# A change to a kernel

A Trainium2 kernel in raw Bass for eight cores. Each change is traced through the code before it is run; then its result is given, and at the end why.

## The inputs

From the reference program:

~~~python
kernel_name = 'mk_recurrent_d1_jaxref_2048_9d3a5e'
def setup_inputs(seed: int = 0):
    np.random.seed(seed)
    _w = jnp.asarray
    def _L0_attn_setup():
        import jax, jax.numpy as jnp
        import numpy as np
        D_HEAD = 64
        WINDOW = 64
        ROPE_BASE = 10000.0
        def _rope(x):
            L, d = (x.shape[-2], x.shape[-1])
            half = d // 2
            inv_freq = 1.0 / ROPE_BASE ** (jnp.arange(half, dtype=jnp.float32) / half)
            ang = jnp.arange(L, dtype=jnp.float32)[:, None] * inv_freq
            cos, sin = (jnp.cos(ang), jnp.sin(ang))
            x1, x2 = (x[..., :half], x[..., half:])
            return jnp.concatenate([x1 * cos - x2 * sin, x1 * sin + x2 * cos], axis=-1)
        key = jax.random.key(seed)
        ks = jax.random.split(key, 4)
        B, L, D, H = (4, 2048, 2048, 2048)
        nh = H // D_HEAD
        S = 16
        u = jax.random.normal(ks[0], (B, L, D), jnp.float32)
        Wqkv = jax.random.normal(ks[1], (3 * H, D), jnp.float32) / np.sqrt(D)
        bqkv = jnp.zeros((3 * H,), jnp.float32)
        Wo = jax.random.normal(ks[2], (D, H), jnp.float32) / np.sqrt(H)
        bo = jnp.zeros((D,), jnp.float32)
        sinks = jax.random.normal(ks[3], (nh, S, D_HEAD), jnp.float32) / np.sqrt(D_HEAD)
        return {'u': u, 'Wqkv': Wqkv, 'bqkv': bqkv, 'Wo': Wo, 'bo': bo, 'sinks': sinks}
    _L0_attn_in = _L0_attn_setup()
    def _L0_ffn_setup():
        import jax, jax.numpy as jnp
        import numpy as np
        HIDDEN = 2048
        INTER = 8192
        BATCH, LOCAL_SEQ = (2, 4096)
        key = jax.random.key(seed)
        k1, k2, k3 = jax.random.split(key, 3)
        h_shard = jax.random.normal(k1, (BATCH, LOCAL_SEQ, HIDDEN), dtype=jnp.float32)
        w_gate_up = jax.random.normal(k2, (2 * INTER, HIDDEN), dtype=jnp.float32) * 0.02
        w_down = jax.random.normal(k3, (HIDDEN, INTER), dtype=jnp.float32) * 0.02
        return {'h_shard': h_shard, 'w_gate_up': w_gate_up, 'w_down': w_down}
    _L0_ffn_in = _L0_ffn_setup()
    _d = {
        "L0_attn_u": _L0_attn_in["u"],
        "L0_attn_Wqkv": _L0_attn_in["Wqkv"],
        "L0_attn_bqkv": _L0_attn_in["bqkv"],
        "L0_attn_Wo": _L0_attn_in["Wo"],
        "L0_attn_bo": _L0_attn_in["bo"],
        "L0_attn_sinks": _L0_attn_in["sinks"],
        "L0_ffn_w_gate_up": _L0_ffn_in["w_gate_up"],
        "L0_ffn_w_down": _L0_ffn_in["w_down"],
    }
    _x0 = _d["L0_attn_u"]
    _d["L0_attn_u"] = jax.random.normal(jax.random.fold_in(jax.random.key(seed), 1), (2, 4096, 2048), dtype=_x0.dtype)
    del _x0
    return _d
~~~

## The kernel

This version passes the check below. Parts that the changes do not touch are left out, as marked.

~~~python
import numpy as np
from contextlib import ExitStack
import concourse.bass as bass
import concourse.mybir as mybir
from concourse.bass_utils import run_bass_kernel_spmd
F32 = mybir.dt.float32
BF16 = mybir.dt.bfloat16
AF = mybir.ActivationFunctionType
OP = mybir.AluOpType
B, L, D = 2, 4096, 2048
NCORE = 8
TOK = 1024
HALO = 64
EXT = TOK + 2 * HALO
NT = EXT // 128
DH, NH, NS = 64, 32, 16
NG = 8
NCH = 64
NEG = -1.0e30
BIG = 3.0e38
SW = 272
NSLOT_RING = 6
LO_CH = 26
CHUNKS = [1, 3, 3, 3, 3, 3, 3, 3, 4, 38]
NPT = 128
LAG = 4
def chunk_base(st):
    return sum(CHUNKS[:st])
def stage_units(st):
    out = []
    ch = list(range(chunk_base(st), chunk_base(st + 1)))
    def chunk():
        if ch:
            c = ch.pop(0)
            out.extend([("g", c, 0), ("g", c, 1), ("u", c, 0), ("u", c, 1)])
    if st == 0:
        for tt in range(NT):
            out.extend([("v", 0, tt), ("v", 1, tt)])
    if st < NG:
        out.extend([("q", st, i) for i in range(4)])
        chunk()
        out.extend([("k", st, i) for i in range(6)])
        chunk()
        if st >= 2:
            out.extend([("v", st, tt) for tt in range(NT)])
    while ch:
        chunk()
    return out
WEIGHT = {"q": 8, "k": 6, "v": 4, "g": 8, "u": 8}
NST = len(CHUNKS)
def steps_of(st):
    if st < 1 or st > NG:
        return 0, 0
    return 16 * (st - 1), 16 * st + (LAG if st == NG else 0)
def steps_after(st, k):
    lo, hi = steps_of(st)
    us = stage_units(st)
    tot = sum(WEIGHT[u[0]] for u in us)
    before = sum(WEIGHT[u[0]] for u in us[:k])
    upto = before + WEIGHT[us[k][0]]
    return range(lo + before * (hi - lo) // tot, lo + upto * (hi - lo) // tot)
def unit_table():
    idx = {}
    for st in range(NST):
        for u in stage_units(st):
            idx[u] = len(idx)
    return idx
UNIT = unit_table()
NU = len(UNIT)
def slot_list():
    slots, end = [], []
    for st in range(NST):
        for kind, x, i in stage_units(st):
            if kind == "v" and i == 0:
                for part in range(2):
                    slots.append(("v", x, part))
                    end.append(UNIT[("v", x, NT - 1)] + 1)
            elif kind == "q" and i % 2 == 0:
                slots.append(("q", x, i // 2))
                end.append(UNIT[("q", x, i + 1)] + 1)
            elif kind == "k" and i % 3 == 0:
                slots.append(("k", x, i // 3))
                end.append(UNIT[("k", x, i + 2)] + 1)
            elif kind in ("g", "u") and i == 0:
                slots.append((kind, x, 0))
                end.append(UNIT[(kind, x, 1)] + 1)
# ... lines 87 to 93 left out
SLOTS, SLOT_END = slot_list()
SLOT = {s: i for i, s in enumerate(SLOTS)}
NSLOT = len(SLOTS)
Q_RANGE = [(0, 512), (512, 512)]
K_RANGE = [(0, 384), (384, 384), (768, 384)]
def build_program():
    nc = bass.Bass("TRN2", target_bir_lowering=False)
    def din(name, shape):
        return nc.dram_tensor(name, shape, F32, kind="ExternalInput").ap()
# ... lines 103 to 109 left out
    d_snk_n = din("sinks_n", [32, 16 * 128])
    d_cos = din("cos_t", [128, EXT])
    d_sin = din("sin_t", [128, EXT])
    d_msk = din("masks", [128, 3 * 288])
    d_id = din("ident", [128, 128])
    d_out = nc.dram_tensor("out_t", [16, 128, TOK], F32, kind="ExternalOutput").ap()
    d_o = nc.dram_tensor("o_scr", [16, 128, TOK], BF16, kind="Internal").ap()
    base = (nc.sbuf_base + 63) // 64 * 64
    top = [base]
    def sb(name, shape, dt, at=None):
        per = int(np.prod(shape[1:])) * (4 if dt == F32 else 2)
        off = top[0] if at is None else at[0]
        t = nc.alloc_sbuf_tensor_at(name, shape, dt, offset=off)
        (top if at is None else at)[0] = off + (per + 31) // 32 * 32
        return t
# ... lines 125 to 138 left out
    hg_at = top[0]
# ... lines 140 to 147 left out
    def hid(c):
        return h_lo[:, c, :] if c < LO_CH else h_hi[:, c - LO_CH, :]
    at = [lo_at]
# ... lines 151 to 153 left out
    at = [hi_at]
    q_pad = [sb(f"q_pad{i}", [128, 2, 2, TOK], BF16, at) for i in range(2)]
    k_c = [sb(f"k_c{i}", [128, 2, EXT], BF16, at) for i in range(2)]
    v_p = [sb(f"v_p{i}", [128, NT, 2, 192], BF16, at) for i in range(2)]
    x1s = sb("x1s", [128, EXT], F32, at)
# ... lines 159 to 161 left out
    xr = [sb(f"xr{i}", [128, 2, 512], BF16, at) for i in range(2)]
    cos_t = sb("cos_sb", [128, EXT], F32, at)
    sin_t = sb("sin_sb", [128, EXT], F32, at)
    sm = [sb(f"sm{i}", [128, 2 * SW], F32, at) for i in range(2)]
    p_bf = [sb(f"p{i}", [128, 2 * SW], BF16, at) for i in range(3)]
    pt_sb = [sb(f"pt{i}", [128, 640], BF16, at) for i in range(2)]
    o_buf = [sb(f"o_buf{i}", [128, TOK], BF16, at) for i in range(2)]
    vb = [sb(f"vb{i}", [128, 256], F32, at) for i in range(2)]
    snk_n = sb("snk_n", [128, 16 * 128], BF16, at)
    snk_t = sb("snk_t", [128, 16 * NS], BF16, at)
    msk = sb("msk", [128, 3 * 288], F32, at)
    att_end = at[0]
    assert att_end <= nc.sbuf_usable_end, (att_end, nc.sbuf_usable_end)
    at = [xn_at]
# ... lines 176 to 178 left out
    at = [hg_at]
    ob = [sb(f"ob{i + 2}", [128, 512], F32, at) for i in range(2)] + ob_x
    at = [rest_at]
    ut = [sb(f"ut{i}", [128, 512], F32, at) for i in range(4)]
    assert at[0] <= nc.sbuf_usable_end
    with ExitStack() as es:
        eg = es.enter_context
        def ps(name, shape, dt):
            return eg(nc.psum_tensor(name, shape, dt))
        bank = [ps(f"bank{i}", [128, 512], F32) for i in range(4)]
        with ExitStack() as ln:
            ps_tr = [ln.enter_context(nc.psum_tensor(f"ps_tr{i}", [128, 8, 128], BF16))
                     for i in range(4)]
        ps_a = ps("ps_a", [128, 512], F32)
        ps_b = ps("ps_b", [128, 512], F32)
        ps_t = ps("ps_t", [128, 1024], BF16)
        ps_o = ps("ps_o", [128, 512], F32)
        def sem(name):
            return eg(nc.semaphore(name))
# ... lines 198 to 208 left out
        s_free = [sem(f"s_free{i}") for i in range(4)]
        s_tab = sem("s_tab")
        s_vb = [sem(f"s_vb{i}") for i in range(2)]
        s_snk = sem("s_snk")
        s_z = sem("s_z")
        s_rope = sem("s_rope")
        s_rel = [sem(f"s_rel{i}") for i in range(2)]
        s_tg = sem("s_tg")
        s_sc = sem("s_sc")
        s_mx = sem("s_mx")
        s_ex = sem("s_ex")
        s_nm = sem("s_nm")
        s_tp = sem("s_tp")
        s_pt = sem("s_pt")
        s_av = sem("s_av")
        s_oe = sem("s_oe")
        s_os = [sem(f"s_os{i}") for i in range(2)]
# ... lines 226 to 232 left out
        def n_ranges(r, p):
            return (r + 2 - p) // 2
        @block.sync
        def _(s):
# ... lines 237 to 239 left out
            s.dma_start(out=vb[0][:], in_=d_vb[0:1, :].broadcast_to([128, 256])).then_inc(s_vb[0], 16)
            s.dma_start(out=vb[1][:], in_=d_vb[1:2, :].broadcast_to([128, 256])).then_inc(s_vb[1], 16)
            for tt in range(4, NT):
                s.wait_ge(s_xn, tt - 3)
                s.dma_start(out=u_tok[tt % 4][:],
                            in_=d_u[tt * 128:(tt + 1) * 128, :]).then_inc(s_u[tt % 4], 16)
            s.dma_start(out=b_qk[:], in_=d_bqk).then_inc(s_tab, 16)
            s.dma_start(out=cos_t[:], in_=d_cos).then_inc(s_tab, 16)
            s.dma_start(out=sin_t[:], in_=d_sin).then_inc(s_tab, 16)
            s.dma_start(out=msk[:], in_=d_msk).then_inc(s_tab, 16)
            s.dma_start(out=bo_pc[:], in_=d_bo).then_inc(s_tab, 16)
            s.wait_ge(s_z, 5)
            for g in range(NG):
                if g >= 2:
                    s.wait_ge(s_sc, 16 * (g - 1))
                for i in range(5):
                    r = 5 * g + i
                    s.wait_ge(s_rope, r + 1)
                    off, ln = Q_RANGE[i] if i < 2 else K_RANGE[i - 2]
                    for x in range(2):
                        for h in range(4):
                            row = 64 * (h % 2) + 32 * x
                            if i < 2:
                                dst = q_pad[g % 2][row:row + 32, h // 2, h % 2, off:off + ln]
                            else:
                                dst = k_c[g % 2][row:row + 32, h // 2, off:off + ln]
                            s.dma_start(out=dst, in_=xr[r % 2][32 * h:32 * h + 32, x, 0:ln]
                                        ).then_inc(s_rel[r % 2], 16)
                if g >= 1 and g + 1 < NG:
                    gn = g + 1
                    n = UNIT[("v", gn - 2, NT - 1)]
                    s.wait_ge(s_free[n % 4], n // 4 + 1)
                    s.dma_start(out=vb[gn % 2][:], in_=d_vb[gn:gn + 1, :].broadcast_to([128, 256])
                                ).then_inc(s_vb[gn % 2], 16)
# ... lines 274 to 292 left out
        def _(g):
# ... lines 294 to 296 left out
            g.memset(v_p[0][:], 0.0).then_inc(s_z, 1)
            g.memset(v_p[1][:], 0.0).then_inc(s_z, 1)
            g.memset(q_pad[0][:], 0.0).then_inc(s_z, 1)
            g.memset(q_pad[1][:], 0.0).then_inc(s_z, 1)
            g.memset(snk_n[:], 0.0).then_inc(s_z, 1)
            g.wait_ge(s_z, 5)
            g.dma_start(out=snk_n[0:32, :], in_=d_snk_n).then_inc(s_snk, 16)
            g.dma_start(out=snk_t[:], in_=d_snk_t).then_inc(s_snk, 16)
            for i in range(NSLOT_RING, NSLOT):
                g.wait_ge(s_mm, SLOT_END[i - NSLOT_RING])
# ... lines 307 to 309 left out
        def _(t):
            t.wait_ge(s_id, 16)
            def weights(kind, x, part):
                i = SLOT[(kind, x, part)]
                t.wait_ge(s_w[i % NSLOT_RING], 16 * (i // NSLOT_RING + 1))
                return ring[i % NSLOT_RING]
            def held(kind, x, part):
                return ring[SLOT[(kind, x, part)] % NSLOT_RING]
            def bank_of(n):
                if n >= 4:
                    t.wait_ge(s_free[n % 4], n // 4)
                return bank[n % 4]
            def values(x, tt):
                wa, wb = (weights if tt == 0 else held)("v", x, 0), (weights if tt == 0 else held)("v", x, 1)
                p = bank_of(UNIT[("v", x, tt)])
                for kc in range(16):
                    w = wa if kc < 8 else wb
                    ins = t.matmul(p[:, 0:256], xn[:, kc, tt * 128:(tt + 1) * 128],
                                   w[:, (kc % 8) * 256:(kc % 8 + 1) * 256],
                                   start=(kc == 0), stop=(kc == 15))
                ins.then_inc(s_mm, 1)
            def project(w, p, lo, ln):
                for kc in range(16):
                    ins = t.matmul(p[:, 0:ln], w[:, kc * 128:(kc + 1) * 128],
                                   xn[:, kc, lo:lo + ln], start=(kc == 0), stop=(kc == 15))
                ins.then_inc(s_mm, 1)
            def scores(j):
                g, pp, qt = j // 16, j // 8 % 2, j % 8
                c = j // 8
                if j % 16 == 0:
                    for p in range(2):
                        t.wait_ge(s_rel[p], 128 * n_ranges(5 * g + 4, p))
                if j >= 1:
                    t.wait_ge(s_mx, j)
                q = [q_pad[g % 2][:, pp, hh, qt * 128:(qt + 1) * 128] for hh in range(2)]
                keys = k_c[g % 2][:, pp, qt * 128:qt * 128 + 256]
                snk = snk_t[:, c * NS:(c + 1) * NS]
                t.matmul(ps_a[:, 0:256], q[0], keys, start=True, stop=True)
                t.matmul(ps_a[:, 256:272], q[0], snk, start=True, stop=True)
                t.matmul(ps_b[:, 16:272], q[1], keys, start=True, stop=True)
                t.matmul(ps_b[:, 0:16], q[1], snk, start=True, stop=True).then_inc(s_sc, 1)
            def transposes(j):
                t.wait_ge(s_nm, j + 1)
                if j >= 1:
                    t.wait_ge(s_pt, j)
                p = p_bf[j % 3]
                for n, col in enumerate((0, 128, 256, 288, 416)):
                    ins = t.transpose(ps_t[:, n * 128:(n + 1) * 128], p[:, col:col + 128], id_bf[:])
                ins.then_inc(s_tp, 1)
            def weighted(j):
                g, pp, qt = j // 16, j // 8 % 2, j % 8
                c = j // 8
                if j % 16 == 0:
                    n = UNIT[("v", g, NT - 1)]
                    t.wait_ge(s_free[n % 4], n // 4 + 1)
                t.wait_ge(s_pt, j + 1)
                if j >= 1:
                    t.wait_ge(s_oe, j)
                pt, v = pt_sb[j % 2], v_p[g % 2]
                o = ps_o[:, 0:128]
                t.matmul(o, v[:, qt, pp, 0:128], pt[:, 0:128], start=True, stop=False)
                t.matmul(o, v[:, qt + 1, pp, 0:128], pt[:, 128:256], start=False, stop=False)
                t.matmul(o, snk_n[:, c * 128:(c + 1) * 128], pt[:, 256:384], start=False, stop=False)
                t.matmul(o, v[:, qt, pp, 64:192], pt[:, 384:512], start=False, stop=False)
                t.matmul(o, v[:, qt + 1, pp, 64:192], pt[:, 512:640], start=False,
                         stop=True).then_inc(s_av, 1)
            for st in range(NST):
                for k, (kind, x, i) in enumerate(stage_units(st)):
# ... lines 378 to 404 left out
                    for j in steps_after(st, k):
                        if j == 0:
                            t.wait_ge(s_snk, 32)
                            t.wait_ge(s_z, 5)
                        if j < NPT:
# ... lines 410 to 414 left out
            for i in range(2):
                n = UNIT[("u", NCH - 1, i)]
                t.wait_ge(s_free[n % 4], n // 4 + 1)
            for oc in range(16):
                n = NU + 4 * oc
# ... lines 420 to 439 left out
        def _(v):
            def statistics(tt):
                v.wait_ge(s_u[tt % 4], 16 * (tt // 4 + 1))
                if tt >= 2:
                    v.wait_ge(s_xn, tt - 1)
                for n in range(4):
                    v.bn_stats(stats[tt % 2][:, n, :], u_tok[tt % 4][:, n * 512:(n + 1) * 512])
                v.drain()
                v.bn_aggr(mv[tt % 2][:], stats[tt % 2][:].rearrange("p a b -> p (a b)"))
                v.drain()
                v.tensor_scalar_add(var[tt % 2][:], mv[tt % 2][:, 1:2], 1e-5).then_inc(s_var, 1)
            def reciprocal_deviation(tt):
                v.wait_ge(s_sq, tt + 1)
                v.reciprocal(rstd[tt % 2][:], sq[tt % 2][:])
                v.drain()
                v.tensor_scalar(nmr[tt % 2][:], mv[tt % 2][:, 0:1], rstd[tt % 2][:], -1.0,
                                OP.mult, OP.mult).then_inc(s_st, 1)
            def first_half(tt):
                v.wait_ge(s_tr, 2 * tt + 1)
                v.tensor_copy(xn[:, 0:8, tt * 128:(tt + 1) * 128],
                              ps_tr[(2 * tt) % 4][:]).then_inc(s_x0, 1)
            def evict_values(x, tt):
                n = UNIT[("v", x, tt)]
                v.wait_ge(s_mm, n + 1)
                if tt == 0:
                    if x < 2:
                        v.wait_ge(s_z, x + 1)
                    v.wait_ge(s_vb[x % 2], 16 * (x // 2 + 1))
                    if x >= 2:
                        v.wait_ge(s_av, 16 * (x - 1))
                dst = v_p[x % 2][:, tt, :, :].rearrange("p a (b c) -> p a b c", b=3)[:, :, 0:3:2, :]
                v.tensor_tensor(dst,
                                bank[n % 4][:, 0:256].rearrange("p (a b c) -> p a b c", a=2, b=2),
                                vb[x % 2][:].rearrange("p (a b c) -> p a b c", a=2, b=2),
                                OP.add).then_inc(s_free[n % 4], 1)
            def rotate(kind, x, i):
                parts = 2 if kind == "q" else 3
                off, ln = (Q_RANGE if kind == "q" else K_RANGE)[i % parts]
                lo = off + HALO if kind == "q" else off
                r = 5 * x + (i % parts) + (0 if kind == "q" else 2)
                n, n1 = UNIT[(kind, x, i)], UNIT[(kind, x, i - parts)]
                col = 4 * x + (1 if kind == "q" else 3)
                cs, sn, x1 = cos_t[:, lo:lo + ln], sin_t[:, lo:lo + ln], x1s[:, off:off + ln]
                p, b2 = bank[n % 4][:, 0:ln], b_qk[:, col:col + 1]
                v.wait_ge(s_mm, n + 1)
                v.drain()
                v.scalar_tensor_tensor(tB[:, 0:ln], p, b2, sn, OP.add, OP.mult)
                v.scalar_tensor_tensor(tC[:, 0:ln], p, b2, cs, OP.add, OP.mult).then_inc(s_free[n % 4], 1)
                v.wait_ge(s_free[n1 % 4], n1 // 4 + 1)
                v.tensor_tensor(tA[:, 0:ln], x1, cs, OP.mult)
                v.tensor_tensor(x1, x1, sn, OP.mult)
                if r >= 2:
                    v.wait_ge(s_rel[r % 2], 128 * (r // 2))
                v.drain()
                v.tensor_tensor(xr[r % 2][:, 0, 0:ln], tA[:, 0:ln], tB[:, 0:ln], OP.subtract)
                v.tensor_tensor(xr[r % 2][:, 1, 0:ln], x1, tC[:, 0:ln], OP.add).then_inc(s_rope, 1)
            def gate(x, i):
                n = UNIT[("g", x, i)]
                v.wait_ge(s_tg, 2 * x + i + 1)
                v.scalar_tensor_tensor(hg[i][:], tg[i][:], 1.0, bank[n % 4][:],
                                       OP.add, OP.mult).then_inc(s_free[n % 4], 1)
            def hidden(x, i, silu):
# ... lines 502 to 511 left out
                else:
                    v.drain()
                    v.scalar_tensor_tensor(dst, hg[i][:], 0.5, bank[n % 4][:],
                                           OP.mult, OP.mult).then_inc(s_free[n % 4], 1)
            def maxima(j):
                v.wait_ge(s_sc, j + 1)
                if j >= 2:
                    v.wait_ge(s_ex, j - 1)
                qt = j % 8
                mo = 288 * (0 if qt == 0 else (2 if qt == 7 else 1))
                v.tensor_tensor_reduce(sm[j % 2][:, 0:SW], ps_a[:, 0:SW], msk[:, mo + 16:mo + 288],
                                       -0.125, BIG, OP.add, OP.min, n2[j % 2][:, 0:1])
                v.tensor_tensor_reduce(sm[j % 2][:, SW:2 * SW], ps_b[:, 0:SW], msk[:, mo:mo + SW],
                                       -0.125, BIG, OP.add, OP.min, n2[j % 2][:, 1:2]).then_inc(s_mx, 1)
            def normalise(j):
                v.wait_ge(s_ex, j + 1)
                v.reciprocal(rc[j % 2][:], rs[j % 3][:])
                v.drain()
                p = p_bf[j % 3]
                v.tensor_scalar_mul(p[:, 0:SW], p[:, 0:SW], rc[j % 2][:, 0:1])
                v.tensor_scalar_mul(p[:, SW:2 * SW], p[:, SW:2 * SW], rc[j % 2][:, 1:2]).then_inc(s_nm, 1)
            def evict_transposes(j):
                v.wait_ge(s_tp, j + 1)
                if j >= 2:
                    v.wait_ge(s_av, j - 1)
                v.tensor_copy(pt_sb[j % 2][:], ps_t[:, 0:640]).then_inc(s_pt, 1)
# ... lines 538 to 550 left out
            for st in range(NST):
                for k, (kind, x, i) in enumerate(stage_units(st)):
# ... lines 553 to 560 left out
                    for j in steps_after(st, k):
# ... lines 562 to 565 left out
                        if 3 <= j < NPT + 3:
                            evict_transposes(j - 3)
            for m in range(32):
# ... lines 569 to 574 left out
                v.scalar_tensor_tensor(ob[m % 4][:], bank[n % 4][:], bo_pc[:, oc:oc + 1], tg[hf][:],
                                       OP.add, OP.mult).then_inc(s_free[n % 4], 1)
                v.wait_ge(s_ut[m % 4], 16 * (m // 4 + 1))
                v.drain()
                v.tensor_tensor(ob[m % 4][:], ob[m % 4][:], ut[m % 4][:], OP.add).then_inc(s_ob, 1)
        @block.scalar
        def _(sc):
            def deviation(tt):
                sc.wait_ge(s_var, tt + 1)
                sc.activation(sq[tt % 2][:], var[tt % 2][:], AF.Sqrt).then_inc(s_sq, 1)
            def normal(tt):
                sc.wait_ge(s_st, tt + 1)
                if tt >= 2:
                    sc.wait_ge(s_tr, 2 * (tt - 1))
                sc.activation(xn_tok[tt % 2][:], u_tok[tt % 4][:], AF.Identity,
                              bias=nmr[tt % 2][:], scale=rstd[tt % 2][:]).then_inc(s_xn, 1)
            def second_half(tt):
                sc.wait_ge(s_tr, 2 * tt + 2)
                sc.activation(xn[:, 8:16, tt * 128:(tt + 1) * 128], ps_tr[(2 * tt + 1) % 4][:],
                              AF.Copy).then_inc(s_x1, 1)
            def first_features(kind, x, i):
                parts = 2 if kind == "q" else 3
                off, ln = (Q_RANGE if kind == "q" else K_RANGE)[i]
                n = UNIT[(kind, x, i)]
                col = 4 * x + (0 if kind == "q" else 2)
                sc.wait_ge(s_mm, n + 1)
                if i == 0 and (x or kind == "k"):
                    sc.wait_ge(s_rope, 5 * x + (0 if kind == "q" else 2))
                sc.activation(x1s[:, off:off + ln], bank[n % 4][:, 0:ln], AF.Identity,
                              bias=b_qk[:, col:col + 1]).then_inc(s_free[n % 4], 1)
            def gate(x, i, silu):
                n = UNIT[("g", x, i)]
                sc.wait_ge(s_mm, n + 1)
                if x >= 1:
                    m = UNIT[("u", x - 1, i)]
                    sc.wait_ge(s_free[m % 4], m // 4 + 1)
                if silu:
                    sc.activation(tg[i][:], bank[n % 4][:], AF.Silu).then_inc(s_free[n % 4], 1)
                else:
                    sc.activation(tg[i][:], bank[n % 4][:], AF.Tanh, scale=0.5).then_inc(s_tg, 1)
            def exponentials(j):
                sc.wait_ge(s_mx, j + 1)
                if j >= 3:
                    sc.wait_ge(s_tp, j - 2)
                for hh in range(2):
                    cols = slice(hh * SW, (hh + 1) * SW)
                    ins = sc.activation(p_bf[j % 3][:, cols], sm[j % 2][:, cols], AF.Exp,
                                        bias=n2[j % 2][:, hh:hh + 1], scale=-1.0,
                                        accum_out=rs[j % 3][:, hh:hh + 1])
                ins.then_inc(s_ex, 1)
            def evict_weighted(j):
                c, qt = j // 8, j % 8
                sc.wait_ge(s_av, j + 1)
                if qt == 0 and c >= 2:
                    sc.wait_ge(s_os[c % 2], 16 * (c // 2))
                sc.activation(o_buf[c % 2][:, qt * 128:(qt + 1) * 128], ps_o[:, 0:128],
                              AF.Copy).then_inc(s_oe, 1)
                if qt == 7:
                    sc.wait_ge(s_oe, j + 1)
                    sc.dma_start(out=d_o[c], in_=o_buf[c % 2][:]).then_inc(s_os[c % 2], 16)
            deviation(0)
            normal(0)
# ... lines 637 to 642 left out
            for st in range(NST):
                for k, (kind, x, i) in enumerate(stage_units(st)):
# ... lines 645 to 648 left out
                    for j in steps_after(st, k):
                        if 1 <= j < NPT + 1:
                            exponentials(j - 1)
                        if 4 <= j < NPT + 4:
                            evict_weighted(j - 4)
            for m in range(32):
                oc, hf = m // 2, m % 2
                n = NU + 4 * oc + hf
                sc.wait_ge(s_mm, NU + 10 * oc + 7 + hf)
                if m >= 2:
                    q = NU + 4 * (oc - 1) + 2 + hf
                    sc.wait_ge(s_free[q % 4], q // 4 + 1)
                sc.activation(tg[hf][:], bank[n % 4][:], AF.Silu).then_inc(s_free[n % 4], 1)
                sc.drain().then_inc(s_gs, 1)
    mybir.codegen_inst_isa_subclasses(nc)
    return nc
def _prep_inputs(L0_attn_u, L0_attn_Wqkv, L0_attn_bqkv, L0_attn_Wo, L0_attn_bo,
# ... lines 666 to 672 left out
    sinks = np.asarray(L0_attn_sinks, dtype=f)
    Wgu = np.asarray(L0_ffn_w_gate_up, dtype=f)
    Wd = np.asarray(L0_ffn_w_down, dtype=f)
    def rows_of(g, x):
        return np.concatenate([np.arange(64 * h + 32 * x, 64 * h + 32 * x + 32)
                               for h in range(4 * g, 4 * g + 4)])
    def stationary(W):
        return W.reshape(128, 16, 128).transpose(2, 1, 0).reshape(128, 2048)
    w_slots = np.empty((NSLOT, 128, 2048), f)
    for n, (kind, x, part) in enumerate(SLOTS):
        if kind == "v":
            W = Wqkv[4096 + 256 * x:4096 + 256 * (x + 1), 1024 * part:1024 * (part + 1)]
            w_slots[n] = W.reshape(256, 8, 128).transpose(2, 1, 0).reshape(128, 2048)
        elif kind in ("q", "k"):
            w_slots[n] = stationary(Wqkv[(0 if kind == "q" else 2048) + rows_of(x, part)])
        elif kind in ("g", "u"):
# ... lines 689 to 702 left out
    sinks_n = np.zeros((32, 16 * 128), f)
    for c in range(16):
        for hh in range(2):
            sk = sinks[2 * c + hh]
            sinks_t[64 * hh:64 * hh + 64, c * NS:(c + 1) * NS] = sk.T
            sinks_n[16 * hh:16 * hh + 16, c * 128 + 64 * hh:c * 128 + 64 * hh + 64] = sk
    ident = np.eye(128, dtype=f)
# ... lines 710 to 713 left out
    for c in range(NCORE):
        b, q4 = c // 4, c % 4
        start = q4 * TOK
        u_ext = np.zeros((EXT, D), f)
        lo, hi = max(0, start - HALO), min(L, start + TOK + HALO)
# ... lines 719 to 722 left out
        cos_t = np.ascontiguousarray(np.tile(np.cos(ang).astype(f), (4, 1)))
        sin_t = np.ascontiguousarray(np.tile(np.sin(ang).astype(f), (4, 1)))
        ii, jj = np.arange(128)[:, None], np.arange(256)[None, :]
        masks = np.zeros((128, 3, 288), f)
        for v in range(3):
            mm = np.where((jj >= ii) & (jj <= ii + 128), 0.0, NEG).astype(f)
            if v == 0 and q4 == 0:
                mm[:, 0:64] = NEG
            if v == 2 and q4 == 3:
                mm[:, 192:256] = NEG
            masks[:, v, 16:272] = mm
        in_maps.append(dict(
            u_ext=u_ext, u_t=u_t, w_slots=w_slots, b_qk=b_qk, v_bias=v_bias, bo_pc=bo_pc,
            sinks_t=sinks_t, sinks_n=sinks_n, cos_t=cos_t, sin_t=sin_t,
            masks=np.ascontiguousarray(masks.reshape(128, 3 * 288)), ident=ident))
    return in_maps
def kernel(L0_attn_u, L0_attn_Wqkv, L0_attn_bqkv, L0_attn_Wo, L0_attn_bo,
           L0_attn_sinks, L0_ffn_w_gate_up, L0_ffn_w_down):
    in_maps = _prep_inputs(L0_attn_u, L0_attn_Wqkv, L0_attn_bqkv, L0_attn_Wo,
                           L0_attn_bo, L0_attn_sinks, L0_ffn_w_gate_up,
                           L0_ffn_w_down)
    nc = build_program()
    res = run_bass_kernel_spmd(nc, in_maps, core_ids=list(range(NCORE)))
    out = np.empty((B, L, D), np.float32)
    for c in range(NCORE):
        b, q4 = c // 4, c % 4
        out[b, q4 * TOK:(q4 + 1) * TOK] = res.results[c]["out_t"].reshape(D, TOK).T
    return out
~~~

## The check

Each version is built for the chip and then run in the instruction-level simulator with its race detector on. The run must end, and the outputs must be finite and agree with the reference within bounds. A version can fail by a data race, a semaphore race, a deadlock, NaN or inf, wrong values, a read of memory that it has not written, or a refusal by the build. The simulator fills memory that was never written with NaN and refuses most reads of bytes that still belong to an earlier tile.

## Change 1, to the kernel above

~~~diff
--- before.py
+++ after.py
@@ -18,10 +18,10 @@
 NCH = 64
 NEG = -1.0e30
 BIG = 3.0e38
-SW = 272
+SW = 208
 NSLOT_RING = 6
-LO_CH = 26
-CHUNKS = [1, 3, 3, 3, 3, 3, 3, 3, 4, 38]
+LO_CH = 23
+CHUNKS = [2, 4, 2, 2, 2, 2, 2, 2, 5, 41]
 NPT = 128
 LAG = 4
 def chunk_base(st):
@@ -29,22 +29,25 @@
 def stage_units(st):
     out = []
     ch = list(range(chunk_base(st), chunk_base(st + 1)))
-    def chunk():
-        if ch:
-            c = ch.pop(0)
-            out.extend([("g", c, 0), ("g", c, 1), ("u", c, 0), ("u", c, 1)])
+    halves = [(kind, c) for c in ch for kind in ("g", "u")]
+    def half_chunk():
+        if halves:
+            kind, c = halves.pop(0)
+            out.extend([(kind, c, 0), (kind, c, 1)])
     if st == 0:
         for tt in range(NT):
             out.extend([("v", 0, tt), ("v", 1, tt)])
     if st < NG:
-        out.extend([("q", st, i) for i in range(4)])
-        chunk()
-        out.extend([("k", st, i) for i in range(6)])
-        chunk()
+        for i in range(2):
+            out.extend([("q", st, i), ("q", st, i + 2)])
+            half_chunk()
+        for i in range(3):
+            out.extend([("k", st, i), ("k", st, i + 3)])
+            half_chunk()
         if st >= 2:
             out.extend([("v", st, tt) for tt in range(NT)])
-    while ch:
-        chunk()
+    while halves:
+        half_chunk()
     return out
 WEIGHT = {"q": 8, "k": 6, "v": 4, "g": 8, "u": 8}
 NST = len(CHUNKS)
@@ -55,10 +58,9 @@
 def steps_after(st, k):
     lo, hi = steps_of(st)
     us = stage_units(st)
-    tot = sum(WEIGHT[u[0]] for u in us)
-    before = sum(WEIGHT[u[0]] for u in us[:k])
-    upto = before + WEIGHT[us[k][0]]
-    return range(lo + before * (hi - lo) // tot, lo + upto * (hi - lo) // tot)
+    w = [0 if i < 2 else WEIGHT[u[0]] for i, u in enumerate(us)]
+    tot, before = sum(w), sum(w[:k])
+    return range(lo + before * (hi - lo) // tot, lo + (before + w[k]) * (hi - lo) // tot)
 def unit_table():
     idx = {}
     for st in range(NST):
@@ -71,19 +73,19 @@
     slots, end = [], []
     for st in range(NST):
         for kind, x, i in stage_units(st):
-            if kind == "v" and i == 0:
-                for part in range(2):
-                    slots.append(("v", x, part))
-                    end.append(UNIT[("v", x, NT - 1)] + 1)
-            elif kind == "q" and i % 2 == 0:
-                slots.append(("q", x, i // 2))
-                end.append(UNIT[("q", x, i + 1)] + 1)
-            elif kind == "k" and i % 3 == 0:
-                slots.append(("k", x, i // 3))
-                end.append(UNIT[("k", x, i + 2)] + 1)
-            elif kind in ("g", "u") and i == 0:
-                slots.append((kind, x, 0))
-                end.append(UNIT[(kind, x, 1)] + 1)
+            if kind == "v":
+                use = [("v", x, 0), ("v", x, 1)]
+            elif kind == "q":
+                use = [("q", x, i // 2)]
+            elif kind == "k":
+                use = [("k", x, i // 3)]
+            else:
+                use = [(kind, x, 0)]
+            for w in use:
+                if w not in slots:
+                    slots.append(w)
+                    end.append(0)
+                end[slots.index(w)] = UNIT[(kind, x, i)] + 1
     for oc in range(16):
         for s in range(4):
             slots.append(("d", oc, s))
@@ -107,13 +109,14 @@
     d_vb = din("v_bias", [NG, 256])
     d_bo = din("bo_pc", [128, 16])
     d_snk_t = din("sinks_t", [128, 16 * NS])
-    d_snk_n = din("sinks_n", [32, 16 * 128])
+    d_snk_n = din("sinks_n", [16, NG * 256])
     d_cos = din("cos_t", [128, EXT])
     d_sin = din("sin_t", [128, EXT])
-    d_msk = din("masks", [128, 3 * 288])
+    d_msk = din("masks", [128, 608])
     d_id = din("ident", [128, 128])
     d_out = nc.dram_tensor("out_t", [16, 128, TOK], F32, kind="ExternalOutput").ap()
     d_o = nc.dram_tensor("o_scr", [16, 128, TOK], BF16, kind="Internal").ap()
+    d_snk_bf = nc.dram_tensor("snk_scr", [16, NG * 256], BF16, kind="Internal").ap()
     base = (nc.sbuf_base + 63) // 64 * 64
     top = [base]
     def sb(name, shape, dt, at=None):
@@ -152,10 +155,12 @@
     xn_tok = [sb(f"xn_tok{i}", [128, D], BF16, at) for i in range(2)]
     assert at[0] <= hi_at
     at = [hi_at]
-    q_pad = [sb(f"q_pad{i}", [128, 2, 2, TOK], BF16, at) for i in range(2)]
+    q_pad = [sb(f"q_pad{i}", [128, 2, 16, 128], BF16, at) for i in range(2)]
     k_c = [sb(f"k_c{i}", [128, 2, EXT], BF16, at) for i in range(2)]
-    v_p = [sb(f"v_p{i}", [128, NT, 2, 192], BF16, at) for i in range(2)]
-    x1s = sb("x1s", [128, EXT], F32, at)
+    v_t = [sb(f"v_t{i}", [128, NT, 256], BF16, at) for i in range(2)]
+    v_lo = [sb(f"v_lo{i}", [128, NT, 256], BF16, at) for i in range(2)]
+    v_up = [sb(f"v_up{i}", [128, NT, 256], BF16, at) for i in range(2)]
+    x1s = [sb(f"x1s{i}", [128, 512], F32, at) for i in range(2)]
     tA = sb("tA", [128, 512], F32, at)
     tB = sb("tB", [128, 512], F32, at)
     tC = sb("tC", [128, 512], F32, at)
@@ -164,12 +169,11 @@
     sin_t = sb("sin_sb", [128, EXT], F32, at)
     sm = [sb(f"sm{i}", [128, 2 * SW], F32, at) for i in range(2)]
     p_bf = [sb(f"p{i}", [128, 2 * SW], BF16, at) for i in range(3)]
-    pt_sb = [sb(f"pt{i}", [128, 640], BF16, at) for i in range(2)]
+    pt_sb = [sb(f"pt{i}", [128, 512], BF16, at) for i in range(2)]
     o_buf = [sb(f"o_buf{i}", [128, TOK], BF16, at) for i in range(2)]
     vb = [sb(f"vb{i}", [128, 256], F32, at) for i in range(2)]
-    snk_n = sb("snk_n", [128, 16 * 128], BF16, at)
     snk_t = sb("snk_t", [128, 16 * NS], BF16, at)
-    msk = sb("msk", [128, 3 * 288], F32, at)
+    msk = sb("msk", [128, 608], F32, at)
     att_end = at[0]
     assert att_end <= nc.sbuf_usable_end, (att_end, nc.sbuf_usable_end)
     at = [xn_at]
@@ -189,8 +193,7 @@
         with ExitStack() as ln:
             ps_tr = [ln.enter_context(nc.psum_tensor(f"ps_tr{i}", [128, 8, 128], BF16))
                      for i in range(4)]
-        ps_a = ps("ps_a", [128, 512], F32)
-        ps_b = ps("ps_b", [128, 512], F32)
+        ps_s = [ps(f"ps_s{i}", [128, 512], F32) for i in range(2)]
         ps_t = ps("ps_t", [128, 1024], BF16)
         ps_o = ps("ps_o", [128, 512], F32)
         def sem(name):
@@ -222,6 +225,7 @@
         s_pt = sem("s_pt")
         s_av = sem("s_av")
         s_oe = sem("s_oe")
+        s_vs = [sem(f"s_vs{i}") for i in range(2)]
         s_os = [sem(f"s_os{i}") for i in range(2)]
         s_ol = sem("s_ol")
         s_ut = [sem(f"s_ut{i}") for i in range(4)]
@@ -248,7 +252,21 @@
             s.dma_start(out=sin_t[:], in_=d_sin).then_inc(s_tab, 16)
             s.dma_start(out=msk[:], in_=d_msk).then_inc(s_tab, 16)
             s.dma_start(out=bo_pc[:], in_=d_bo).then_inc(s_tab, 16)
-            s.wait_ge(s_z, 5)
+            s.wait_ge(s_snk, 32)
+            def value_halves(g):
+                n = UNIT[("v", g, NT - 1)]
+                s.wait_ge(s_free[n % 4], n // 4 + 1)
+                if g >= 2:
+                    s.wait_ge(s_av, 16 * (g - 1))
+                snk = d_snk_bf[:, g * 256:(g + 1) * 256].rearrange("p (o f) -> p o f", o=1)
+                snk = snk.broadcast_to([16, NT, 256])
+                s.dma_start(out=v_lo[g % 2][0:64], in_=v_t[g % 2][0:64]).then_inc(s_vs[g % 2], 16)
+                s.dma_start(out=v_lo[g % 2][64:80], in_=snk).then_inc(s_vs[g % 2], 16)
+                s.dma_start(out=v_up[g % 2][16:80], in_=v_t[g % 2][64:128]).then_inc(s_vs[g % 2], 16)
+                s.dma_start(out=v_up[g % 2][0:16], in_=snk).then_inc(s_vs[g % 2], 16)
+            value_halves(0)
+            value_halves(1)
+            s.wait_ge(s_z, 2)
             for g in range(NG):
                 if g >= 2:
                     s.wait_ge(s_sc, 16 * (g - 1))
@@ -259,12 +277,16 @@
                     for x in range(2):
                         for h in range(4):
                             row = 64 * (h % 2) + 32 * x
+                            src = xr[r % 2][32 * h:32 * h + 32, x, 0:ln]
                             if i < 2:
-                                dst = q_pad[g % 2][row:row + 32, h // 2, h % 2, off:off + ln]
+                                col = 64 * (h % 2)
+                                dst = q_pad[g % 2][row:row + 32, h // 2, 8 * i:8 * i + 8, col:col + 64]
+                                src = src.rearrange("p (b q) -> p b q", q=64)
                             else:
                                 dst = k_c[g % 2][row:row + 32, h // 2, off:off + ln]
-                            s.dma_start(out=dst, in_=xr[r % 2][32 * h:32 * h + 32, x, 0:ln]
-                                        ).then_inc(s_rel[r % 2], 16)
+                            s.dma_start(out=dst, in_=src).then_inc(s_rel[r % 2], 16)
+                if g >= 2:
+                    value_halves(g)
                 if g >= 1 and g + 1 < NG:
                     gn = g + 1
                     n = UNIT[("v", gn - 2, NT - 1)]
@@ -294,13 +316,9 @@
             g.dma_start(out=id_bf[:], in_=d_id).then_inc(s_id, 16)
             for i in range(NSLOT_RING):
                 g.dma_start(out=ring[i][:], in_=d_w[i]).then_inc(s_w[i], 16)
-            g.memset(v_p[0][:], 0.0).then_inc(s_z, 1)
-            g.memset(v_p[1][:], 0.0).then_inc(s_z, 1)
             g.memset(q_pad[0][:], 0.0).then_inc(s_z, 1)
             g.memset(q_pad[1][:], 0.0).then_inc(s_z, 1)
-            g.memset(snk_n[:], 0.0).then_inc(s_z, 1)
-            g.wait_ge(s_z, 5)
-            g.dma_start(out=snk_n[0:32, :], in_=d_snk_n).then_inc(s_snk, 16)
+            g.dma_start(out=d_snk_bf, in_=d_snk_n).then_inc(s_snk, 16)
             g.dma_start(out=snk_t[:], in_=d_snk_t).then_inc(s_snk, 16)
             for i in range(NSLOT_RING, NSLOT):
                 g.wait_ge(s_mm, SLOT_END[i - NSLOT_RING])
@@ -339,39 +357,40 @@
                 if j % 16 == 0:
                     for p in range(2):
                         t.wait_ge(s_rel[p], 128 * n_ranges(5 * g + 4, p))
-                if j >= 1:
-                    t.wait_ge(s_mx, j)
-                q = [q_pad[g % 2][:, pp, hh, qt * 128:(qt + 1) * 128] for hh in range(2)]
-                keys = k_c[g % 2][:, pp, qt * 128:qt * 128 + 256]
+                if j >= 2:
+                    t.wait_ge(s_mx, j - 1)
+                q = [q_pad[g % 2][:, pp, 2 * qt + b, :] for b in range(2)]
+                key = [k_c[g % 2][:, pp, (2 * qt + b) * 64:(2 * qt + b) * 64 + 192] for b in range(2)]
                 snk = snk_t[:, c * NS:(c + 1) * NS]
-                t.matmul(ps_a[:, 0:256], q[0], keys, start=True, stop=True)
-                t.matmul(ps_a[:, 256:272], q[0], snk, start=True, stop=True)
-                t.matmul(ps_b[:, 16:272], q[1], keys, start=True, stop=True)
-                t.matmul(ps_b[:, 0:16], q[1], snk, start=True, stop=True).then_inc(s_sc, 1)
+                ps = ps_s[j % 2]
+                t.matmul(ps[:, 0:192], q[0], key[0], start=True, stop=True)
+                t.matmul(ps[:, 192:208], q[0], snk, start=True, stop=True)
+                t.matmul(ps[:, 208:224], q[1], snk, start=True, stop=True)
+                t.matmul(ps[:, 224:416], q[1], key[1], start=True, stop=True).then_inc(s_sc, 1)
             def transposes(j):
                 t.wait_ge(s_nm, j + 1)
                 if j >= 1:
                     t.wait_ge(s_pt, j)
                 p = p_bf[j % 3]
-                for n, col in enumerate((0, 128, 256, 288, 416)):
+                for n, col in enumerate((0, 128, 208, 288)):
                     ins = t.transpose(ps_t[:, n * 128:(n + 1) * 128], p[:, col:col + 128], id_bf[:])
                 ins.then_inc(s_tp, 1)
             def weighted(j):
                 g, pp, qt = j // 16, j // 8 % 2, j % 8
-                c = j // 8
                 if j % 16 == 0:
                     n = UNIT[("v", g, NT - 1)]
                     t.wait_ge(s_free[n % 4], n // 4 + 1)
+                    t.wait_ge(s_vs[g % 2], 64 * (g // 2 + 1))
                 t.wait_ge(s_pt, j + 1)
-                if j >= 1:
+                if j >= 2 and j % 2 == 0:
                     t.wait_ge(s_oe, j)
-                pt, v = pt_sb[j % 2], v_p[g % 2]
-                o = ps_o[:, 0:128]
-                t.matmul(o, v[:, qt, pp, 0:128], pt[:, 0:128], start=True, stop=False)
-                t.matmul(o, v[:, qt + 1, pp, 0:128], pt[:, 128:256], start=False, stop=False)
-                t.matmul(o, snk_n[:, c * 128:(c + 1) * 128], pt[:, 256:384], start=False, stop=False)
-                t.matmul(o, v[:, qt, pp, 64:192], pt[:, 384:512], start=False, stop=False)
-                t.matmul(o, v[:, qt + 1, pp, 64:192], pt[:, 512:640], start=False,
+                pt = pt_sb[j % 2]
+                f = slice(pp * 128, (pp + 1) * 128)
+                o = [ps_o[:, (2 * (j % 2) + b) * 128:(2 * (j % 2) + b + 1) * 128] for b in range(2)]
+                t.matmul(o[0], v_t[g % 2][:, qt, f], pt[:, 0:128], start=True, stop=False)
+                t.matmul(o[0], v_lo[g % 2][0:80, qt + 1, f], pt[0:80, 128:256], start=False, stop=True)
+                t.matmul(o[1], v_up[g % 2][0:80, qt, f], pt[0:80, 256:384], start=True, stop=False)
+                t.matmul(o[1], v_t[g % 2][:, qt + 1, f], pt[:, 384:512], start=False,
                          stop=True).then_inc(s_av, 1)
             for st in range(NST):
                 for k, (kind, x, i) in enumerate(stage_units(st)):
@@ -405,7 +424,7 @@
                     for j in steps_after(st, k):
                         if j == 0:
                             t.wait_ge(s_snk, 32)
-                            t.wait_ge(s_z, 5)
+                            t.wait_ge(s_z, 2)
                         if j < NPT:
                             scores(j)
                         if 3 <= j < NPT + 3:
@@ -462,15 +481,10 @@
                 n = UNIT[("v", x, tt)]
                 v.wait_ge(s_mm, n + 1)
                 if tt == 0:
-                    if x < 2:
-                        v.wait_ge(s_z, x + 1)
                     v.wait_ge(s_vb[x % 2], 16 * (x // 2 + 1))
                     if x >= 2:
                         v.wait_ge(s_av, 16 * (x - 1))
-                dst = v_p[x % 2][:, tt, :, :].rearrange("p a (b c) -> p a b c", b=3)[:, :, 0:3:2, :]
-                v.tensor_tensor(dst,
-                                bank[n % 4][:, 0:256].rearrange("p (a b c) -> p a b c", a=2, b=2),
-                                vb[x % 2][:].rearrange("p (a b c) -> p a b c", a=2, b=2),
+                v.tensor_tensor(v_t[x % 2][:, tt, :], bank[n % 4][:, 0:256], vb[x % 2][:],
                                 OP.add).then_inc(s_free[n % 4], 1)
             def rotate(kind, x, i):
                 parts = 2 if kind == "q" else 3
@@ -479,7 +493,7 @@
                 r = 5 * x + (i % parts) + (0 if kind == "q" else 2)
                 n, n1 = UNIT[(kind, x, i)], UNIT[(kind, x, i - parts)]
                 col = 4 * x + (1 if kind == "q" else 3)
-                cs, sn, x1 = cos_t[:, lo:lo + ln], sin_t[:, lo:lo + ln], x1s[:, off:off + ln]
+                cs, sn, x1 = cos_t[:, lo:lo + ln], sin_t[:, lo:lo + ln], x1s[r % 2][:, 0:ln]
                 p, b2 = bank[n % 4][:, 0:ln], b_qk[:, col:col + 1]
                 v.wait_ge(s_mm, n + 1)
                 v.drain()
@@ -518,10 +532,12 @@
                 if j >= 2:
                     v.wait_ge(s_ex, j - 1)
                 qt = j % 8
-                mo = 288 * (0 if qt == 0 else (2 if qt == 7 else 1))
-                v.tensor_tensor_reduce(sm[j % 2][:, 0:SW], ps_a[:, 0:SW], msk[:, mo + 16:mo + 288],
+                m0 = 0 if qt == 0 else 208
+                m1 = 400 if qt == 7 else 192
+                v.tensor_tensor_reduce(sm[j % 2][:, 0:SW], ps_s[j % 2][:, 0:SW], msk[:, m0:m0 + SW],
                                        -0.125, BIG, OP.add, OP.min, n2[j % 2][:, 0:1])
-                v.tensor_tensor_reduce(sm[j % 2][:, SW:2 * SW], ps_b[:, 0:SW], msk[:, mo:mo + SW],
+                v.tensor_tensor_reduce(sm[j % 2][:, SW:2 * SW], ps_s[j % 2][:, SW:2 * SW],
+                                       msk[:, m1:m1 + SW],
                                        -0.125, BIG, OP.add, OP.min, n2[j % 2][:, 1:2]).then_inc(s_mx, 1)
             def normalise(j):
                 v.wait_ge(s_ex, j + 1)
@@ -530,11 +546,6 @@
                 p = p_bf[j % 3]
                 v.tensor_scalar_mul(p[:, 0:SW], p[:, 0:SW], rc[j % 2][:, 0:1])
                 v.tensor_scalar_mul(p[:, SW:2 * SW], p[:, SW:2 * SW], rc[j % 2][:, 1:2]).then_inc(s_nm, 1)
-            def evict_transposes(j):
-                v.wait_ge(s_tp, j + 1)
-                if j >= 2:
-                    v.wait_ge(s_av, j - 1)
-                v.tensor_copy(pt_sb[j % 2][:], ps_t[:, 0:640]).then_inc(s_pt, 1)
             statistics(0)
             reciprocal_deviation(0)
             for tt in range(NT):
@@ -563,8 +574,6 @@
                             maxima(j)
                         if 2 <= j < NPT + 2:
                             normalise(j - 2)
-                        if 3 <= j < NPT + 3:
-                            evict_transposes(j - 3)
             for m in range(32):
                 oc, hf = m // 2, m % 2
                 n = NU + 4 * oc + 2 + hf
@@ -598,9 +607,10 @@
                 n = UNIT[(kind, x, i)]
                 col = 4 * x + (0 if kind == "q" else 2)
                 sc.wait_ge(s_mm, n + 1)
-                if i == 0 and (x or kind == "k"):
-                    sc.wait_ge(s_rope, 5 * x + (0 if kind == "q" else 2))
-                sc.activation(x1s[:, off:off + ln], bank[n % 4][:, 0:ln], AF.Identity,
+                r = 5 * x + i + (0 if kind == "q" else 2)
+                if r >= 2:
+                    sc.wait_ge(s_rope, r - 1)
+                sc.activation(x1s[r % 2][:, 0:ln], bank[n % 4][:, 0:ln], AF.Identity,
                               bias=b_qk[:, col:col + 1]).then_inc(s_free[n % 4], 1)
             def gate(x, i, silu):
                 n = UNIT[("g", x, i)]
@@ -622,13 +632,21 @@
                                         bias=n2[j % 2][:, hh:hh + 1], scale=-1.0,
                                         accum_out=rs[j % 3][:, hh:hh + 1])
                 ins.then_inc(s_ex, 1)
+            def evict_transposes(j):
+                sc.wait_ge(s_tp, j + 1)
+                if j >= 2:
+                    sc.wait_ge(s_av, j - 1)
+                sc.activation(pt_sb[j % 2][:], ps_t[:, 0:512], AF.Copy).then_inc(s_pt, 1)
             def evict_weighted(j):
                 c, qt = j // 8, j % 8
                 sc.wait_ge(s_av, j + 1)
-                if qt == 0 and c >= 2:
+                if qt == 1 and c >= 2:
                     sc.wait_ge(s_os[c % 2], 16 * (c // 2))
-                sc.activation(o_buf[c % 2][:, qt * 128:(qt + 1) * 128], ps_o[:, 0:128],
-                              AF.Copy).then_inc(s_oe, 1)
+                for hh in range(2):
+                    rows = slice(64 * hh, 64 * hh + 64)
+                    src = ps_o[rows, :].rearrange("p (b h q) -> p b h q", h=2, q=64)[:, :, hh, :]
+                    dst = o_buf[c % 2][rows, (qt - 1) * 128:(qt + 1) * 128].rearrange("p (b q) -> p b q", q=64)
+                    sc.activation(dst, src, AF.Copy).then_inc(s_oe, 1)
                 if qt == 7:
                     sc.wait_ge(s_oe, j + 1)
                     sc.dma_start(out=d_o[c], in_=o_buf[c % 2][:]).then_inc(s_os[c % 2], 16)
@@ -649,7 +667,9 @@
                     for j in steps_after(st, k):
                         if 1 <= j < NPT + 1:
                             exponentials(j - 1)
-                        if 4 <= j < NPT + 4:
+                        if 3 <= j < NPT + 3:
+                            evict_transposes(j - 3)
+                        if 4 <= j < NPT + 4 and j % 2 == 1:
                             evict_weighted(j - 4)
             for m in range(32):
                 oc, hf = m // 2, m % 2
@@ -700,12 +720,11 @@
     v_bias = np.ascontiguousarray(bqkv[4096:].reshape(NG, 256))
     bo_pc = np.ascontiguousarray(bo.reshape(16, 128).T)
     sinks_t = np.empty((128, 16 * NS), f)
-    sinks_n = np.zeros((32, 16 * 128), f)
+    sinks_n = np.ascontiguousarray(sinks.transpose(1, 0, 2).reshape(NS, NH * DH))
     for c in range(16):
         for hh in range(2):
             sk = sinks[2 * c + hh]
             sinks_t[64 * hh:64 * hh + 64, c * NS:(c + 1) * NS] = sk.T
-            sinks_n[16 * hh:16 * hh + 16, c * 128 + 64 * hh:c * 128 + 64 * hh + 64] = sk
     ident = np.eye(128, dtype=f)
     _lg = f(np.log(10000.0))
     _ex = (np.arange(32, dtype=f) / f(32)).astype(f)
@@ -722,19 +741,19 @@
         ang = (inv32[:, None] * pos.astype(f)).astype(f).astype(np.float64)
         cos_t = np.ascontiguousarray(np.tile(np.cos(ang).astype(f), (4, 1)))
         sin_t = np.ascontiguousarray(np.tile(np.sin(ang).astype(f), (4, 1)))
-        ii, jj = np.arange(128)[:, None], np.arange(256)[None, :]
-        masks = np.zeros((128, 3, 288), f)
-        for v in range(3):
-            mm = np.where((jj >= ii) & (jj <= ii + 128), 0.0, NEG).astype(f)
-            if v == 0 and q4 == 0:
-                mm[:, 0:64] = NEG
-            if v == 2 and q4 == 3:
-                mm[:, 192:256] = NEG
-            masks[:, v, 16:272] = mm
+        ii, jj = np.arange(64)[:, None], np.arange(192)[None, :]
+        mid = np.where((jj >= ii) & (jj <= ii + 128), 0.0, NEG).astype(f)
+        first, last = mid.copy(), mid.copy()
+        if q4 == 0:
+            first[:, 0:64] = NEG
+        if q4 == 3:
+            last[:, 128:192] = NEG
+        gap = np.zeros((64, NS), f)
+        masks = np.tile(np.concatenate([first, gap, mid, gap, last], axis=1), (2, 1))
         in_maps.append(dict(
             u_ext=u_ext, u_t=u_t, w_slots=w_slots, b_qk=b_qk, v_bias=v_bias, bo_pc=bo_pc,
             sinks_t=sinks_t, sinks_n=sinks_n, cos_t=cos_t, sin_t=sin_t,
-            masks=np.ascontiguousarray(masks.reshape(128, 3 * 288)), ident=ident))
+            masks=np.ascontiguousarray(masks), ident=ident))
     return in_maps
 def kernel(L0_attn_u, L0_attn_Wqkv, L0_attn_bqkv, L0_attn_Wo, L0_attn_bo,
            L0_attn_sinks, L0_ffn_w_gate_up, L0_ffn_w_down):
~~~

### Trace

1. Diff in order.
 - Constants: SW 208, LO_CH 23, new CHUNKS.
 - `stage_units`: pairs q(i,i+2) and k(i,i+3), with half-chunks between them.
 - `steps_after`: zero weight for the first two units.
 - `slot_list`: slot end is the last use.
 - DRAM: `sinks_n` [16,2048], masks [128,608], scratch `d_snk_bf`.
 - SBUF: `q_pad` reshaped; `v_t`, `v_lo`, `v_up` replace `v_p`; two `x1s`; `snk_n` gone.
 - PSUM: `ps_s[2]` replaces `ps_a`/`ps_b`. Semaphore: `s_vs[2]` added.
 - sync: `value_halves`, blocked q copies. gpsimd: two memsets, sink scratch copy.
 - PE: scores, transposes and weighted rewritten.
 - Vector: `evict_values`, `rotate`, `maxima`; transposed eviction moves to Scalar.
 - Scalar: `x1s` waits, `evict_transposes`, paired `evict_weighted`.
 - Host: sinks and masks.

2. Chunks: 2+4+6·2+5+41 = 64 = NCH. Stages 0 to 8 hold 23 = LO_CH, so `h_hi` still begins with stage 9. Steps: stage 8 runs lo=112 to hi=132; dropping two weights changes both `tot` and `before`, and the last unit still ends at hi. Every j from 0 to 131 occurs once.

3. Ring. Stage 0 slots: v0a, v0b, v1a, v1b, qa, qb, g0, u0, ka, kb, g1, u1. Slot 10 (g1) waits for qa's end, now q1, which precedes g1. Slot 11 waits for q3, which precedes u1. In a middle stage the slots are qa, qb, g, u, ka, kb, g', u', v, v, and the next stage's qa waits for ka's end, k2, before the v units. Does any load wait for a unit that needs that load? None in these orders. The PE dispatch lines are left out; `weights` and `held` take kind and part, so they index the same slots.

4. Space in attention: values +13824, x1s −512, sm −1024, p −768, pt −512, snk_n −4096, msk −1024: net +5888 bytes. Three fewer chunks of 2048 bytes in `h_lo` give −6144. The line forming `hi_at` is left out, so the absolute total cannot be formed; if that address follows `h_lo`, the end falls 256 bytes. PSUM stays four banks plus four.

5. Scores, j=0: `q_pad[...,2*qt+b,:]` holds head 0 in columns 0:64 on rows 0:64, and head 1 in 64:128 on rows 64:128; the rest is zeroed. Range i copies 512 columns as [32,8,64] into blocks 8i..8i+7, the same shape on both sides. Block b of tile qt has keys from (2qt+b)·64, 192 long; the last, block 15, ends at 960+192=1152=EXT. Columns 0:192, 192:208, 208:224 and 224:416 tile 416 columns of one bank. Each matmul is its own start/stop group; the Trainium skill's PSUM page says `first_mm` clears bits and not data, so the earlier columns survive.

6. Masks: first 0:192, gap to 208, mid to 400, gap to 416, last to 608. m0 = 0 or 208 gives keys then gap; m1 = 192 or 400 gives gap then keys. Both match the score layout. Block 0 hides 64 left keys and block 15 hides local 128:192, ext 1088 onward. These agree with the old masks.

7. Transposes at 0, 128, 208, 288; the last ends at 416. Segment 1, rows 0:80: keys 128:192, then 16 sinks. `v_lo` has tile rows 0:64, then sinks at 64:80. Segment 2, rows 0:80: sinks, then keys 0:64, which are tile qt's rows 64:128; `v_up[0:16]` is sinks and `[16:80]` is `v_t[64:128]`. Segment 3 is tile qt+1 in full. K=80 operands start at partition 0 on both sides. Sink columns g·256+pp·128 are heads 4g+2pp and the next. Values agree.

8. Can `v_lo` be read unwritten or overwritten early? PE: `t.wait_ge(s_vs[g % 2], 64 * (g // 2 + 1))`; four copies of 16 per group give 64, 128, up to 256. A later group's copies start after `s.wait_ge(s_av, 16 * (g - 1))`, so they cannot fill an earlier count. The sources wait for `s_free` of v(g,8). Scratch `d_snk_bf` is written by gpsimd's casting copy; sync waits `s_snk` for 32, both copies in full.

9. Vector overwrites `v_t[x%2]` while sync's copies of group x−2 might read it? Vector waits `s_av` ≥ 16(x−1); weighted of group x−2 itself followed the `s_vs` wait, so those copies landed. That chain closes it.

10. Sync order: value_halves(0) and (1) need v evictions of stage 0, which need vb[0], vb[1] issued earlier, and precede the q rotations on Vector. r=2 then needs s_rel, served in iteration 0. For g=2: s_sc≥16 comes at step 15; value_halves(2) needs s_av≥16, from PE step 19. Stage 2's v units lie after 116 of 152 weight, about step 28, so PE has issued it. vb(3) follows v(2), long before v(3). Group 7 ends the same way without a vb load. No cycle.

11. `x1s[r%2]`: Scalar waits s_rope ≥ r−1, so rotate r−2 is complete; at r=2 that is rotate 0. Rotate r waits `s_free` of n1 before reading. Widths are 512 and 384, inside 512.

12. `ps_s`: scores(j) waits s_mx≥j−1, thus maxima(j−2), the last reader of that bank. `ps_t`: transposes(j) waits s_pt≥j. `pt_sb` reuse: Scalar waits s_av≥j−1, weighted(j−2).

13. `ps_o` is shared by a pair. Could PE write while Scalar reads? Even j waits s_oe≥j; odd j follows on PE. Eviction runs for odd pairs only: loop j=5 evicts 1, j=131 evicts 127. Two increments each give 2, …, 128, equal to j+1. At j=2 the wait of 2 is met after pair 0,1. Scalar reads only after s_av≥j+1 and PE then holds at j+1. Groups o[0] and o[1] are sequential, so a start does not disturb an open group.

14. Eviction takes rows 64hh and columns (b,h=hh,q), shape [64,4,64], to o_buf columns (qt−1)·128, 256 wide: blocks 2(qt−1)..2qt+1. First write of a chunk row is now qt=1, where the s_os wait was moved. ACT may read PSUM bf16 and fp32.

15. Cross-engine lag: Scalar step j waits s_tp for transposes(j−3), whose PE predecessors need s_mx j−1, s_nm j−2 and s_pt j−3, all made at steps before j. PE's transpose/weighted dispatch is partly unseen. Removed `s_z` waits guarded memsets of `v_p` and `snk_n` that are gone; q copies and scores wait for 2.

16. Between g and u halves lie q/k units; hg[i] persists until its hidden, and the next gate waits s_free of u(x−1,i). `hidden`'s first `h_hi` wait is left out; s_oe and s_os totals stay 128 and 16 per chunk, so nothing printed upsets it.

17. Forecast: no fault found. The riskiest access is PE's read of `v_lo`/`v_up`, closed by the `s_vs` wait; the remainder of the doubt is unseen space and dispatch lines. A pass is expected.

Verdict before the run: it passes the check (chance of passing: 86 in 100).

### Result

The version passed the check. It also gave the right result on a Trainium2 chip.

## Why change 1 passed

A near version failed with a data race:

~~~text
RaceCondition: Single-core race (core 0)
WRITE(hg0_73) without proper synchronization with prior op READ(snk_n_114) that updates s_vs0 to 64, but this WRITE only waited on s_vs0 >= 0. The prior op is SDMA packets on HWDGE queue of SP (qSPDynamicHW) engines 0,1,2,3,4,5,6,7,8,9,10,11,12,13,14,15 (#19 on engine 0).
Prior Instruction I-155 :  SP DMACopy out=[dt.bfloat16@v_up0_92_set:[[2304, 16], [256, 9], [1, 256]]] in=[dt.bfloat16@snk_n_114_set:[[2048, 16], [0, 9], [1, 256]]] queue=qSPDynamicHW mode=Copy oob_is_err=True cce_op=AluOpType.bypass single_packet=False ant_dge_precooked=False  update:S[s_vs0]+=16
[cut]
~~~

From that version to this one:

~~~diff
--- before.py
+++ after.py
@@ -117,4 +117,5 @@
     d_out = nc.dram_tensor("out_t", [16, 128, TOK], F32, kind="ExternalOutput").ap()
     d_o = nc.dram_tensor("o_scr", [16, 128, TOK], BF16, kind="Internal").ap()
+    d_snk_bf = nc.dram_tensor("snk_scr", [16, NG * 256], BF16, kind="Internal").ap()
     base = (nc.sbuf_base + 63) // 64 * 64
     top = [base]
@@ -172,5 +173,4 @@
     o_buf = [sb(f"o_buf{i}", [128, TOK], BF16, at) for i in range(2)]
     vb = [sb(f"vb{i}", [128, 256], F32, at) for i in range(2)]
-    snk_n = sb("snk_n", [16, NG * 256], BF16, [hg_at])
     snk_t = sb("snk_t", [128, 16 * NS], BF16, at)
     msk = sb("msk", [128, 608], F32, at)
@@ -259,5 +259,5 @@
                 if g >= 2:
                     s.wait_ge(s_av, 16 * (g - 1))
-                snk = snk_n[:, g * 256:(g + 1) * 256].rearrange("p (o f) -> p o f", o=1)
+                snk = d_snk_bf[:, g * 256:(g + 1) * 256].rearrange("p (o f) -> p o f", o=1)
                 snk = snk.broadcast_to([16, NT, 256])
                 s.dma_start(out=v_lo[g % 2][0:64], in_=v_t[g % 2][0:64]).then_inc(s_vs[g % 2], 16)
@@ -319,5 +319,5 @@
             g.memset(q_pad[0][:], 0.0).then_inc(s_z, 1)
             g.memset(q_pad[1][:], 0.0).then_inc(s_z, 1)
-            g.dma_start(out=snk_n[:], in_=d_snk_n).then_inc(s_snk, 16)
+            g.dma_start(out=d_snk_bf, in_=d_snk_n).then_inc(s_snk, 16)
             g.dma_start(out=snk_t[:], in_=d_snk_t).then_inc(s_snk, 16)
             for i in range(NSLOT_RING, NSLOT):
~~~

The easiest place to break is the sink source that sync copies into `v_lo` and `v_up` for every group, from `value_halves(0)` to `value_halves(7)`. Its bytes must survive while gate units already run in stage 0.

The near version kept that source in SBUF: `snk_n = sb("snk_n", [16, NG * 256], BF16, [hg_at])`. The message names a write of `hg0` against I-155, the `v_up0` copy that reads `snk_n` and takes `s_vs0` to 64. The write had waited only for `s_vs0 >= 0`. It is likely the first Vector `gate`, which writes `hg[i]` and waits for `s_tg`, not `s_vs`. The printed wait on `s_vs` is PE's, in `weighted`, and no step runs in stage 0. Later groups would also have read overwritten sinks (not run).

Here `d_snk_bf` is its own DRAM tensor. The one printed write is `g.dma_start(out=d_snk_bf, in_=d_snk_n)`, and `s.wait_ge(s_snk, 32)` on sync stands before the first read. No `hg` write can reach it.

The rule, from the message, is that a write must be ordered after an earlier read of the same bytes. The DMA page of the Trainium skill adds that the full semaphore increment marks completion.

The trace in hindsight. The forecast was right. Step 8 decided it: it found the sink scratch written by the casting copy and read after `s_snk` reaches 32. It did not ask whether anything later overwrites that source, the fault of the near version; the DRAM placement closes that. Steps 9, 12 and 13 soundly close the reuse of `v_t`, `pt_sb` and `ps_o`. 

Steps 3, 4, 15 and 16 touched left-out lines: the PE dispatch, the address behind `hi_at`, and the wait in `hidden`. The pass settles that the space fits and that the dispatch neither deadlocks nor races in the simulator; the separate chip run gave the right result.

To carry over. When a constant that is read throughout a phase is placed at an address shared with a working buffer, check the first write of that buffer against the last read of the constant, besides the load before the first read.
